# A change to a kernel

A Trainium2 kernel in raw Bass. Each change is traced through the code before it is run; then its result is given, and at the end why.

## The inputs

From the reference program:

~~~python
kernel_name = 'mk_gps_d2_gnn_r8_e6cf32'
~~~

The reference program's inputs, by name, type and shape:

~~~text
x: float32 [1250, 512]
src: int32 [41250]
dst: int32 [41250]
L0_gnn_Ws_self: float32 [3, 512, 512]
L0_gnn_Ws_neigh: float32 [3, 512, 512]
L0_gnn_bs: float32 [3, 512]
L0_mix_Wq: float32 [512, 512]
L0_mix_Wkv: float32 [1024, 512]
L0_ffn_ln_g: float32 [512]
L0_ffn_ln_b: float32 [512]
L0_ffn_Wq: float32 [512, 512]
L0_ffn_Wk: float32 [512, 512]
L0_ffn_Wv: float32 [512, 512]
L0_ffn_Wo: float32 [512, 512]
L0_ffn_qn_g: float32 [64]
L0_ffn_kn_g: float32 [64]
L0_ffn_gate_W: float32 [512, 8]
L0_ffn_gate_b: float32 [8]
L0_ffn_W1: float32 [8, 512, 256]
L0_ffn_b1: float32 [8, 256]
L0_ffn_W2: float32 [8, 256, 512]
L0_ffn_b2: float32 [8, 512]
L1_gnn_weight: float32 [512, 512]
L1_mix_W_in: float32 [512, 512]
L1_mix_b_in: float32 [512]
L1_mix_Wq: float32 [64, 32]
L1_mix_Wk: float32 [64, 32]
L1_mix_Wv: float32 [64, 64]
L1_mix_W_out: float32 [512, 512]
L1_mix_b_out: float32 [512]
L1_ffn_router_w: float32 [512, 8]
L1_ffn_w1: float32 [8, 512, 256]
L1_ffn_b1: float32 [8, 256]
L1_ffn_w2: float32 [8, 256, 512]
L1_ffn_b2: float32 [8, 512]
~~~

## The kernel

This version passes the check below. Parts that the changes do not touch are left out, as marked.

~~~python
from contextlib import ExitStack
import numpy as np
import concourse.bass as bass
from concourse import mybir
F32 = mybir.dt.float32
F32R = mybir.dt.float32r
BF16 = mybir.dt.bfloat16
I32 = mybir.dt.int32
I16 = mybir.dt.int16
ALU = mybir.AluOpType
ACT = mybir.ActivationFunctionType
AX = mybir.AxisListType
N = 1250
D = 512
P = 125
T = N // P
# ... lines 17 to 29 left out
class Chip:
    def __init__(self, nc, ctx):
        def sb(name, shape, dt):
            return ctx.enter_context(nc.sbuf_tensor(name, shape, dt))
# ... lines 34 to 38 left out
        self.ident = sb("ident", [128, 128], F32)
# ... lines 40 to 47 left out
        self.ps = ctx.enter_context(nc.psum_tensor("ps", [128, 8, 512], F32))
    def semaphore(self, name):
# ... lines 50 to 57 left out
class Edges:
    def __init__(self, nc, ctx):
        def sb(name, shape, dt):
            return ctx.enter_context(nc.sbuf_tensor(name, shape, dt))
# ... lines 62 to 75 left out
def stage_codes(c, m, x, src, dst):
# ... lines 77 to 80 left out
    wbase, low, high, meets = (m.marks[:, k, :] for k in range(4))
    marks = m.marks[:, 4:6, :].rearrange("p a w -> p (a w)")
    ends = m.few[0:2 * WINDOWS, 5:6]
    last, first, rows, before, bases, ones = (m.line[:, k, :] for k in range(6))
    loaded_x, loaded_e, const, iota, step, turned, maxed = map(c.semaphore, (
# ... lines 86 to 89 left out
    with nc.Block() as block:
        @block.sync
        def _(sp):
            sp.dma_start(m.ends[:, 0, :], src.rearrange("(s e) -> s e", s=SUPERS)).then_inc(loaded_e, 16)
            sp.dma_start(m.ends[:, 1, :], dst.rearrange("(s e) -> s e", s=SUPERS)).then_inc(loaded_e, 16)
            sp.dma_start(c.x[0:P], x.rearrange("(t p) d -> p t d", p=P)).then_inc(loaded_x, 16)
            sp.wait_ge(loaded_x, 16)
        @block.gpsimd
        def _(pool):
            nc.gpsimd.memset(c.ident[:], 0.0).then_inc(const, 1)
# ... lines 100 to 113 left out
        def _(v):
# ... lines 115 to 133 left out
            v.wait_ge(turned, 6)
# ... lines 135 to 137 left out
            v.wait_ge(turned, 7)
            nc.vector.tensor_reduce(ends, c.ps[0:2 * WINDOWS, 6, 0:SUPERS], AX.X, ALU.max).then_inc(maxed, 1)
            link(nc.vector.memset(ones, 1.0))
            v.wait_ge(turned, 8)
# ... lines 142 to 156 left out
        def _(pe):
            pe.wait_ge(const, 5)
            for k in range(6):
                pe.wait_ge(step, LOCAL if k < 3 else CODE)
                of = (local if k < 3 else code).rearrange("p (j e) -> p j e", j=SUB)
                nc.tensor.transpose(c.ps[0:P, k, 0:SUPERS], of[:, k % 3, :], c.ident[0:SUPERS, 0:SUPERS]).then_inc(turned, 1)
            pe.wait_ge(step, MARKS)
            nc.tensor.transpose(c.ps[0:2 * WINDOWS, 6, 0:SUPERS], marks, c.ident[0:SUPERS, 0:SUPERS]).then_inc(turned, 1)
            pe.wait_ge(maxed, 1)
            nc.tensor.transpose(c.ps[0:1, 7, 0:2 * WINDOWS], ends, c.ident[0:2 * WINDOWS, 0:2 * WINDOWS]).then_inc(turned, 1)
NORMAL_AT = 12
def stage_adjacency(c, m, nat):
    nc = c.nc
    minus_mean, squares, inverse, shift = (c.small[0:P, k:k + T] for k in range(0, 4 * T, T))
    hot, used, window_done, window_free, local_pool, local_act, squared, kept, moments, inverted = map(c.semaphore, (
        "hot", "used", "window_done", "window_free", "local_pool", "local_act", "squared", "kept", "moments", "inverted"))
    def bounds(engine, w):
        both = engine.value_load(m.bounds[0:1, 0, w:w + 1], min_val=0, max_val=512 * CHUNKS - 1)
        made = engine.value_load(m.bounds[0:1, 1, w:w + 1], min_val=0, max_val=(CHUNKS + PAD) * (WINDOWS + 1))
        return (engine.snap(both >> 9).with_bounds(min_val=0, max_val=CHUNKS - SUB), engine.snap(both & 511).with_bounds(min_val=SUB, max_val=CHUNKS + PAD), made)
    with nc.Block() as block:
        @block.gpsimd
        def _(pool):
            for k in range(CHUNKS + PAD):
                if k % 6:
                    nc.gpsimd.tensor_scalar(m.local_hot[:, k, :], m.iota[:, 0:P], m.lcol[:, k:k + 1], None,
                                            ALU.is_equal).then_inc(local_pool, 2 if k % 6 == 1 else 1)
        @block.vector
        def _(v):
            for w in range(WINDOWS):
                first, end, made = bounds(v, w)
                with v.Fori(first, end, STRIDE * SUB) as r:
                    for j in range(STRIDE * SUB):
                        v.wait_ge(used, made + r + (j + 1))
                        nc.vector.tensor_scalar(m.code_hot[:, j, :], m.iota[:], m.gcol[:, bass.ds(r + j, 1)],
                                                float(-W * w), ALU.subtract, ALU.is_equal).then_inc(hot, 1)
# ... lines 193 to 219 left out
        def _(act):
# ... lines 221 to 236 left out
            nc.scalar.activation(squares, squares, ACT.Sqrt, scale=1.0 / D, bias=c.eps[0:P, :]).then_inc(moments, 2)
            for w in range(WINDOWS):
# ... lines 239 to 241 left out
                nc.scalar.activation(m.counts[:, w % 3],
                                     c.ps[0:P, w % 8, 0:W].rearrange("p (d t) -> p t d", t=T),
                                     ACT.Copy).then_inc(window_free, 1)
# ... lines 245 to 250 left out
        def _(sp):
            for w in range(WINDOWS):
                sp.wait_ge(window_free, w + 1)
                if w:
                    sp.wait_ge(kept, 16 * w)
                sp.dma_start(c.adj[0:P, :, w * (W // T):(w + 1) * (W // T)].bitcast(F32), m.counts[:, w % 3]).then_inc(kept, 16)
            sp.wait_ge(kept, 16 * WINDOWS)
def load_all(block, loads, loaded):
    @block.sync
    def _(sp):
        for to, of in loads:
            sp.dma_start(to, of).then_inc(loaded, 16)
        if loads:
            sp.wait_ge(loaded, 16 * len(loads))
# ... lines 265 to 270 left out
def stage_layernorm(c, nat, to, gains=None, loads=(), twice=False, taken=False):
# ... lines 272 to 276 left out
    with ExitStack() as s:
        stats_done, moments, shifted, rooted, inverted, loaded, normal, made, copied, low_done, scaled = map(c.semaphore, (
            "stats_done", "moments", "shifted", "rooted", "inverted", "loaded", "normal", "made", "copied", "low_done", "scaled"))
        block = s.enter_context(nc.Block())
# ... lines 281 to 283 left out
        def _(act):
# ... lines 285 to 289 left out
            for g, (t0, n, k) in enumerate(tiles):
                act.wait_ge(made, g + 1)
                here, ps = to[0][:, k, t0 * P:(t0 + n) * P], c.ps[:, g % 8, 0:n * P]
                if gains is None:
                    nc.scalar.activation(here, ps, ACT.Copy).then_inc(copied, 1)
# ... lines 295 to 297 left out
        def _(pe):
            for g, (t0, n, k) in enumerate(tiles):
                pe.wait_ge(normal, t0 + n)
                if g >= 8:
                    pe.wait_ge(copied if len(to) == 1 else low_done, g - 7)
                for j in range(n):
                    ins = nc.tensor.transpose(c.ps[:, g % 8, j * P:(j + 1) * P], nat[0:P, t0 + j, 128 * k:128 * k + 128],
                                              c.ident[0:P, 0:P])
                ins.then_inc(made, 1)
        @block.vector
        def _(v):
# ... lines 309 to 330 left out
            for t in range(T):
                nc.vector.tensor_scalar(nat[0:P, t, :], of[0:P, t, :], mv[:, t, 0:1], inverse[:, t:t + 1],
                                        ALU.subtract, ALU.mult).then_inc(normal, 1)
            if len(to) == 2:
                for g, (t0, n, k) in enumerate(tiles):
                    v.wait_ge(copied, g + 1)
                    cols = slice(t0 * P, (t0 + n) * P)
                    nc.vector.tensor_tensor(to[1][:, k, cols], c.ps[:, g % 8, 0:n * P], to[0][:, k, cols].bitcast(F32),
                                            ALU.subtract).then_inc(low_done, 1)
def tiles_on_tensor(c, tiles, loads=(), only_vector=False):
    nc = c.nc
    with ExitStack() as s:
        made, scalar_out, vector_out, scalar_step, vector_step, loaded = map(c.semaphore, (
            "made", "scalar_out", "vector_out", "scalar_step", "vector_step", "loaded"))
        block = s.enter_context(nc.Block())
        @block.sync
        def _(sp):
            for to, of in loads:
                sp.dma_start(to, of).then_inc(loaded, 16)
            if loads:
                sp.wait_ge(loaded, 16 * len(loads))
# ... lines 352 to 368 left out
        def copies(engine, first, step, out):
# ... lines 370 to 374 left out
            for g in range(first, len(tiles), 1 if only_vector else 2):
                engine.wait_ge(made, g + 1)
                rows, cols, _, copy = tiles[g]
                copy(engine, c.ps[0:rows, g % 8, 0:cols], link).then_inc(out, 1)
        if not only_vector:
            @block.scalar
            def _(act):
                copies(act, 0, scalar_step, scalar_out)
        @block.vector
        def _(v):
            copies(v, 0 if only_vector else 1, vector_step, vector_out)
def is_scalar(engine):
    return engine.engine == mybir.EngineType.Activation
def copy_to(to):
    def copy(e, ps, link):
        return e.activation(to, ps, ACT.Copy) if is_scalar(e) else e.tensor_copy(to, ps)
    return copy
# ... lines 392 to 397 left out
def turned_product(w, of, rows, copy, kc=KC):
# ... lines 399 to 406 left out
def stage_degrees(c, nat, loads):
# ... lines 408 to 410 left out
    with ExitStack() as s:
        v_done, p_done, most_done, loaded, made, copied = map(c.semaphore, ("v_done", "p_done", "most_done", "loaded", "made", "copied"))
        tiles = [(t0, n, k) for t0, n in QUERIES for k in range(KC)]
        block = s.enter_context(nc.Block())
        load_all(block, loads, loaded)
        @block.scalar
        def _(act):
            for g, (t0, n, k) in enumerate(tiles):
                act.wait_ge(made, g + 1)
                nc.scalar.activation(c.xt[:, k, t0 * P:(t0 + n) * P], c.ps[:, 6 + g % 2, 0:n * P], ACT.Copy).then_inc(copied, 1)
# ... lines 421 to 496 left out
        def _(pool):
            for ap in aps:
                nc.gpsimd.memset(ap, value)
def stage_linear_quotients(c, qt, kv, tmp):
# ... lines 501 to 503 left out
    with ExitStack() as s:
        made, step, quotient, added = map(c.semaphore, ("made", "step", "quotient", "added"))
        block = s.enter_context(nc.Block())
        @block.tensor
        def _(pe):
            for t in range(T):
                if t >= 4:
                    pe.wait_ge(quotient, t - 3)
                for p in range(4):
                    ins = nc.tensor.matmul(banks[t % 4][:, p // 2, p % 2, :], qt[:, p, t * P:t * P + P], kv[:, p, :],
                                           start=True, stop=True)
                ins.then_inc(made, 1)
        @block.vector
        def _(v):
            link = chain(v, step)
            for t in range(T):
# ... lines 520 to 523 left out
                if t >= 4:
                    v.wait_ge(added, t - 3)
# ... lines 526 to 531 left out
        def _(pool):
            for t in range(T):
                pool.wait_ge(quotient, t + 1)
                x = c.x[0:P, t, :]
                nc.gpsimd.tensor_tensor(x, x, tmp[0:P, t % 4, :], ALU.add).then_inc(added, 1)
def stage_elu(c, tiles, tmp):
    nc = c.nc
    with ExitStack() as s:
        made, low, exped, out = map(c.semaphore, ("made", "low", "exped", "out"))
        block = s.enter_context(nc.Block())
        @block.tensor
        def _(pe):
            for g, (rows, cols, parts, _) in enumerate(tiles):
                if g >= 8:
                    pe.wait_ge(out, g - 7)
                for k, (l, r) in enumerate(parts):
                    ins = nc.tensor.matmul(c.ps[0:rows, g % 8, 0:cols], l, r, start=(k == 0), stop=(k == len(parts) - 1))
                ins.then_inc(made, 1)
        @block.scalar
        def _(act):
            for g, (rows, cols, _, to) in enumerate(tiles):
                act.wait_ge(low, g + 1)
                t = tmp[0:rows, g % 4, 0:cols]
                nc.scalar.activation(t, t, ACT.Exp).then_inc(exped, 1)
        @block.vector
        def _(v):
            for g in range(len(tiles) + 2):
                if g < len(tiles):
                    rows, cols, _, to = tiles[g]
# ... lines 561 to 563 left out
                    nc.vector.tensor_scalar(tmp[0:rows, g % 4, 0:cols], c.ps[0:rows, g % 8, 0:cols], 0.0, None,
                                            ALU.min).then_inc(low, 1)
                if g >= 2:
                    rows, cols, _, to = tiles[g - 2]
                    v.wait_ge(exped, g - 1)
                    nc.vector.scalar_tensor_tensor(to, c.ps[0:rows, (g - 2) % 8, 0:cols], 0.0,
                                                   tmp[0:rows, (g - 2) % 4, 0:cols], ALU.max, ALU.add).then_inc(out, 1)
def counted_sum(nc, ps, counts, parts, flip, exact, before=()):
# ... lines 572 to 575 left out
        ins = nc.tensor.matmul(ps, as_type(l), as_type(r), start=(k == 0), stop=(k == len(pairs) - 1))
# ... lines 577 to 583 left out
def stage_aggregate(c, of_t, to_t, u, b, w, loads, first):
# ... lines 585 to 587 left out
    with ExitStack() as s:
        made, mult, added, out, loaded, degrees = map(c.semaphore, ("made", "mult", "added", "out", "loaded", "degrees"))
        block = s.enter_context(nc.Block())
# ... lines 591 to 605 left out
        def _(v):
# ... lines 607 to 612 left out
            for g, (m, c0, n) in enumerate(tiles):
# ... lines 614 to 622 left out
                nc.vector.tensor_tensor(t, t, c.ps[:, 2 * (g % 4) + 1, 0:n], ALU.add).then_inc(added, 1)
        @block.scalar
        def _(act):
            if first:
                act.wait_ge(degrees, 3)
                nc.scalar.activation(c.out_n[0:P, :], c.out_n[0:P, :], ACT.Sqrt).then_inc(degrees, 1)
            for g, (m, c0, n) in enumerate(tiles):
                act.wait_ge(added, g + 1)
                nc.scalar.activation(to_t[:, m, c0:c0 + n], scratch[:, g % 2, 0:n], ACT.Relu,
                                     bias=b[:, m:m + 1]).then_inc(out, 1)
def stage_aggregate_natural(c, of_t, u, b_all, w):
    nc = c.nc
    with ExitStack() as s:
        made, step, out, taken = map(c.semaphore, ("made", "step", "out", "taken"))
        block = s.enter_context(nc.Block())
# ... lines 638 to 664 left out
def stage_split_product(c, of_t, w, u, scale=None, loads=()):
    nc = c.nc
    with ExitStack() as s:
        made, high, low, scaled, loaded = map(c.semaphore, ("made", "high", "low", "scaled", "loaded"))
        block = s.enter_context(nc.Block())
        load_all(block, loads, loaded)
        @block.tensor
        def _(pe):
            for t in range(T):
                if t >= 8:
                    pe.wait_ge(low, t - 7)
                for k in range(KC):
                    ins = nc.tensor.matmul(c.ps[0:P, t % 8, :], of_t[:, k, t * P:t * P + P], w[:, k, :], start=(k == 0),
                                           stop=(k == KC - 1))
                ins.then_inc(made, 1)
        @block.scalar
        def _(act):
            for t in range(T):
                act.wait_ge(made, t + 1)
                if scale is None:
                    nc.scalar.activation(u[0:P, 0, t, :], c.ps[0:P, t % 8, :], ACT.Copy).then_inc(high, 1)
                else:
                    value = c.scratch[0:P, t % 2, :]
                    if t >= 2:
                        act.wait_ge(low, t - 1)
                    nc.scalar.activation(value, c.ps[0:P, t % 8, :], ACT.Copy, scale=scale[:, t:t + 1]).then_inc(scaled, 1)
                    act.wait_ge(scaled, t + 1)
                    nc.scalar.activation(u[0:P, 0, t, :], value, ACT.Copy).then_inc(high, 1)
        @block.vector
        def _(v):
            for t in range(T):
                v.wait_ge(high, t + 1)
                value = c.ps[0:P, t % 8, :] if scale is None else c.scratch[0:P, t % 2, :]
                nc.vector.tensor_tensor(u[0:P, 1, t, :], value, u[0:P, 0, t, :].bitcast(F32), ALU.subtract).then_inc(low, 1)
def stage_turn_counts(c, rev, staged):
# ... lines 700 to 703 left out
    with ExitStack() as s:
        made, scalar_out, vector_out, placed0, placed1, placed2, placed3 = map(c.semaphore, (
            "made", "scalar_out", "vector_out", "placed0", "placed1", "placed2", "placed3"))
        placed = (placed0, placed1, placed2, placed3)
        block = s.enter_context(nc.Block())
        @block.tensor
        def _(pe):
            for g, (i, t0, n) in enumerate(tiles):
                if g >= 8:
                    pe.wait_ge(vector_out if g % 2 else scalar_out, (g - 8) // 2 + 1)
                for k in range(n):
                    ins = nc.tensor.transpose(c.ps[0:P, g % 8, k * P:(k + 1) * P], adj[:, t0 + k, P * i:P * i + P],
                                              c.ident[0:P, 0:P])
                ins.then_inc(made, 1)
        @block.scalar
        def _(act):
            for g in range(0, len(tiles), 2):
                n = tiles[g][2] * P
                act.wait_ge(made, g + 1)
                if g >= 4:
                    act.wait_ge(placed[g % 4], 16 * (g // 4))
                nc.scalar.activation(staged[:, g % 4, 0:n], c.ps[0:P, g % 8, 0:n], ACT.Copy).then_inc(scalar_out, 1)
        @block.vector
        def _(v):
            for g in range(1, len(tiles), 2):
                n = tiles[g][2] * P
                v.wait_ge(made, g + 1)
                if g >= 4:
                    v.wait_ge(placed[g % 4], 16 * (g // 4))
                nc.vector.tensor_copy(staged[:, g % 4, 0:n], c.ps[0:P, g % 8, 0:n]).then_inc(vector_out, 1)
        @block.sync
        def _(sp):
            for g, (i, t0, n) in enumerate(tiles):
                sp.wait_ge(vector_out if g % 2 else scalar_out, g // 2 + 1)
                sp.dma_start(rev[:, i, t0 * P:(t0 + n) * P].bitcast(F32), staged[:, g % 4, 0:n * P]).then_inc(placed[g % 4], 16)
            for k in range(4):
                sp.wait_ge(placed[k], 16 * uses[k])
def stage_graph_product(c, rev, u):
    nc = c.nc
    with ExitStack() as s:
        made, step, out = map(c.semaphore, ("made", "step", "out"))
        block = s.enter_context(nc.Block())
        @block.tensor
        def _(pe):
            def program(exact):
                for g in range(T):
                    if g >= 8:
                        pe.wait_ge(out, g - 7)
                    own = [(c.ident_r[:, 0:P], u[0:P, part, g, :]) for part in range(2)]
                    counted_sum(nc, c.ps[0:P, g % 8, :], [rev[:, t, g * P:g * P + P] for t in range(T)],
                                [[u[0:P, part, t, :] for t in range(T)] for part in range(2)], False, exact, own).then_inc(made, 1)
            by_counts(c, pe, program)
        @block.vector
        def _(v):
            for g in range(T):
                v.wait_ge(made, g + 1)
                if g >= 2:
                    v.wait_ge(out, g - 1)
                value = c.scratch[0:P, g % 2, :]
                nc.vector.tensor_scalar(value, c.ps[0:P, g % 8, :], c.out_n[0:P, g:g + 1], 0.0, ALU.mult,
                                        ALU.max).then_inc(step, 1)
                v.wait_ge(step, g + 1)
                x = c.x[0:P, g, :]
                nc.vector.tensor_tensor(x, x, value, ALU.add).then_inc(out, 1)
# ... lines 768 to 775 left out
QUERIES = [(0, 4), (4, 4), (8, 2)]
def stage_attention_constants(c, m, kg, loads):
    nc = c.nc
    with ExitStack() as s:
        zeroed, loaded = (c.semaphore(n) for n in ("zeroed", "loaded"))
        block = s.enter_context(nc.Block())
        load_all(block, loads, loaded)
        @block.gpsimd
        def _(pool):
            nc.gpsimd.memset(m.blockones, 0.0).then_inc(zeroed, 1)
            nc.gpsimd.memset(m.mask_n, 0.0).then_inc(zeroed, 1)
            nc.gpsimd.memset(m.mask_t, 0.0).then_inc(zeroed, 1)
            pool.wait_ge(zeroed, 3)
# ... lines 789 to 795 left out
        def _(v):
            nc.vector.tensor_copy(m.identb, c.ident[0:P, 0:P])
            v.wait_ge(zeroed, 3)
            nc.vector.memset(m.blockones[0:64, 0:64], 1.0)
            nc.vector.memset(m.blockones[64:128, 64:128], 1.0)
            nc.vector.tensor_copy(m.one, c.ones[0:P, 0:2])
            nc.vector.tensor_scalar(kg, kg, 8.0, None, ALU.mult)
            for par in range(2):
                nc.vector.tensor_scalar(m.ops[64:65, par, 3, :], c.ones[64:65, 0:1].to_broadcast([1, N]), -1.0, None,
                                        ALU.mult)
class Attention:
    def __init__(self, nc, ctx):
        def sb(name, shape, dt=F32):
            return ctx.enter_context(nc.sbuf_tensor("attention_" + name, shape, dt))
        self.ops = sb("ops", [128, 2, 4, N], F32R)
        self.split = sb("split", [128, 2, 2, N], F32R)
# ... lines 812 to 840 left out
def stage_attention(c, m, vh, gains, wq, wk, ot):
    nc = c.nc
    with ExitStack() as s:
        (loaded, projected, taken, squared, summed, rooted, inverted, united, high, low, placed0, placed1, scored, maxed,
         peaked, diag, rowed, levelled, turned, exped, weighed, divided, sides, high0, high1) = map(c.semaphore, (
# ... lines 846 to 849 left out
        block = s.enter_context(nc.Block())
        def rows(h):
# ... lines 852 to 861 left out
        def _(sp):
            def load(p):
                for to, of in m.loads(p, wk, wq):
                    sp.dma_start(to, of).then_inc(loaded, 16)
            def place(h):
                if h >= 2:
                    sp.wait_ge(weighed, STEPS * (h - 1))
                r, o = rows(h), m.ops[:, h % 2]
                for to, z in ((o[0:64, 1], 0), (o[0:64, 2], 1)):
                    sp.wait_ge(high, 6 * (h // 2) + 3 * (z + 1))
                    sp.dma_start(to.bitcast(F32), m.split[r, z, 0, :].bitcast(F32)).then_inc(high_placed[h % 2], 16)
                sp.wait_ge(low, 6 * (h // 2 + 1))
                for to, z, part in ((o[0:64, 0], 1, 0), (o[64:128, 0], 1, 1), (o[64:128, 1], 0, 0), (o[0:64, 3], 0, 1)):
                    sp.dma_start(to.bitcast(F32), m.split[r, z, part, :].bitcast(F32)).then_inc(placed[h % 2], 16)
            load(1)
            for h in range(HEADS):
                place(h)
                if h % 2 == 0 and 2 <= h // 2 + 1 < PAIRS:
                    sp.wait_ge(projected, 6 * (h // 2))
                    load(h // 2 + 1)
            for par in range(2):
                sp.wait_ge(placed[par], 64 * PAIRS)
                sp.wait_ge(high_placed[par], 32 * PAIRS)
        @block.tensor
        def _(pe):
# ... lines 887 to 934 left out
            def turned_scores(at):
# ... lines 936 to 951 left out
                ins.then_inc(turned, 1)
# ... lines 953 to 990 left out
        def _(act):
            def square(p, j):
# ... lines 993 to 997 left out
                if 6 * p + j >= 2:
                    act.wait_ge(low, 6 * p + j - 1)
                nc.scalar.activation(m.unit[j % 2][:, 0:n], c.ps[:, raw_bank(p, j), 0:n], ACT.Copy).then_inc(taken, 1)
# ... lines 1001 to 1005 left out
            def take_high(p, j):
# ... lines 1007 to 1012 left out
                nc.scalar.activation(m.split[:, z, 0, c0:c0 + n], m.unit[j % 2][:, 0:n], ACT.Copy).then_inc(high, 1)
            def level(h, b):
# ... lines 1015 to 1018 left out
                nc.scalar.activation(m.ops[64:65, h % 2, 2, c0:c0 + n], c.ps[0:1, 4 + (h + b) % 2, 0:n],
                                     ACT.Copy).then_inc(levelled, 1)
            def exp(at):
                q, i0, ni, j = TURNS[at % STEPS]
                w = (i0 + ni) * P - max(i0, j) * P
                act.wait_ge(turned, at + 1)
# ... lines 1025 to 1053 left out
        def _(v):
# ... lines 1055 to 1064 left out
            def take_low(p, j):
                z, c0, n = tiles[j]
                v.wait_ge(high, 6 * p + j + 1)
# ... lines 1068 to 1071 left out
                nc.vector.tensor_tensor(m.split[:, z, 1, c0:c0 + n], m.unit[j % 2][:, 0:n], m.split[:, z, 0, c0:c0 + n].bitcast(F32),
                                        ALU.subtract).then_inc(low, 1)
# ... lines 1074 to 1123 left out
def stage_gate(c, logits, coef):
# ... lines 1125 to 1127 left out
    with ExitStack() as s:
        step, exped = (c.semaphore(n) for n in ("step", "exped"))
        block = s.enter_context(nc.Block())
        @block.vector
        def _(v):
            link = chain(v, step)
            link(nc.vector.tensor_reduce(red[:, 0, :], logits, AX.X, ALU.max))
            link(nc.vector.tensor_tensor(coef, logits, red[:, 0, :].unsqueeze(2).to_broadcast(s8), ALU.subtract))
            v.wait_ge(exped, 1)
            link(nc.vector.tensor_reduce(red[:, 1, :], coef, AX.X, ALU.add))
            link(nc.vector.reciprocal(red[:, 2, :], red[:, 1, :]))
            link(nc.vector.tensor_tensor(coef, coef, red[:, 2, :].unsqueeze(2).to_broadcast(s8), ALU.mult))
        @block.scalar
        def _(act):
            act.wait_ge(step, 2)
            nc.scalar.activation(coef, coef, ACT.Exp).then_inc(exped, 1)
CAPACITY = 512
def stage_route(c, logits, coef, work):
# ... lines 1146 to 1148 left out
    expert, left, same, key, one, two, both, slots, keep, spare = (f[:, k] for k in range(10))
# ... lines 1150 to 1153 left out
    with ExitStack() as s:
        consts, step, counted, exped = map(c.semaphore, ("consts", "step", "counted", "exped"))
        block = s.enter_context(nc.Block())
        @block.gpsimd
        def _(pool):
            nc.gpsimd.iota(expert, [[0, T], [1, 8]], base=0, channel_multiplier=0,
                           allow_small_or_imprecise_dtypes=True).then_inc(consts, 1)
            nc.gpsimd.memset(upper, 1.0).then_inc(consts, 1)
            pool.wait_ge(consts, 2)
            nc.gpsimd.affine_select(out=upper, in_=upper, compare_op=ALU.is_gt, fill=0.0, base=0,
                                    pattern=[[1, P]], channel_multiplier=-1).then_inc(consts, 1)
# ... lines 1165 to 1196 left out
        def _(act):
            act.wait_ge(step, 5 + 3 + 5 + 2)
            nc.scalar.activation(e, d, ACT.Exp).then_inc(exped, 1)
        @block.tensor
        def _(pe):
            pe.wait_ge(step, 5 + 3 + 5 + 1)
            flat = both.rearrange("p t e -> p (t e)")
            nc.tensor.matmul(c.ps[0:P, 0, 0:80], upper, flat, start=True, stop=True)
            nc.tensor.matmul(c.ps[0:P, 1, 0:80], c.ones[0:P, 0:P], flat, start=True, stop=True).then_inc(counted, 1)
class Experts:
# ... lines 1207 to 1209 left out
        self.coef = self.sb("coef", [P, T, 8])[:, :, :]
        self.b1 = self.sb("b1", [128, 20])[:, :]
    def sb(self, part, shape, dt=F32):
        return self.ctx.enter_context(self.nc.sbuf_tensor(f"{self.name}_{part}", shape, dt))
    def place(self):
        self.split = self.sb("split", [128, 2, 2, 2 * KC * 256], F32R)
# ... lines 1216 to 1224 left out
        ins = nc.tensor.matmul(ps, l, r, start=(k == 0), stop=(k == len(pairs) - 1))
    return ins
def stage_experts(c, y, m, w1_d, w2_d):
# ... lines 1228 to 1232 left out
    with ExitStack() as s:
        names = ("loaded0", "loaded1", "split_high", "split_low", "hid_made", "gelued", "hid_high", "hid_low", "eo_made",
                 "eo_out", "biased")
        (loaded0, loaded1, split_high, split_low, hid_made, gelued, hid_high, hid_low, eo_made, eo_out,
         biased) = map(c.semaphore, names)
        loaded = (loaded0, loaded1)
        block = s.enter_context(nc.Block())
        @block.sync
        def _(sp):
            with sp.Fori(1, 4) as i:
                for par in range(2):
                    sp.wait_ge(split_low, i * 4 + 2 * (par - 1))
                    for to, of in m.loads(i * 2 + par, par, w1_d, w2_d):
                        sp.dma_start(to, of).then_inc(loaded[par], 16)
        @block.gpsimd
        def _(pool):
            with pool.Fori(0, 4) as i:
                for par in range(2):
                    for k, half in enumerate(halves):
                        pool.wait_ge(split_high, i * 4 + (2 * par + k + 1))
                        nc.gpsimd.tensor_tensor(m.split[:, par, 1, half], m.raw[:, par, half], m.split[:, par, 0, half].bitcast(F32),
                                                ALU.subtract).then_inc(split_low, 1)
        @block.tensor
        def _(pe):
            with pe.Fori(0, 4) as i:
                for par in range(2):
                    e = i * 2 + par
                    pe.wait_ge(split_low, i * 4 + (2 * par + 1))
                    for q, (f, c0, n) in enumerate(tiles):
# ... lines 1262 to 1273 left out
        def _(act):
# ... lines 1275 to 1278 left out
            with act.Fori(0, 4) as i:
                for par in range(2):
# ... lines 1281 to 1283 left out
                    for half in halves:
                        nc.scalar.activation(m.split[:, par, 0, half], m.raw[:, par, half], ACT.Copy).then_inc(split_high, 1)
                    bias = m.b1[:, 16 + 2 * par:18 + 2 * par]
                    nc.scalar.activation(bias, m.b1[:, bass.ds(e * 2, 2)], ACT.Copy).then_inc(biased, 1)
                    act.wait_ge(biased, e + 1)
                    for q, (f, c0, n) in enumerate(tiles):
# ... lines 1290 to 1294 left out
                        nc.scalar.activation(m.hid[:, 0, f, c0:c0 + n], m.gelu[:, q % 2, 0:n], ACT.Copy).then_inc(hid_high, 1)
        @block.vector
        def _(v):
            v.sem_inc(eo_out, 5)
            v.sem_inc(hid_low, 2)
            with v.Fori(0, 4) as i:
                for par in range(2):
                    e = i * 2 + par
                    for q, (f, c0, n) in enumerate(tiles):
                        v.wait_ge(hid_high, e * 6 + (q + 1))
                        nc.vector.tensor_tensor(m.hid[:, 1, f, c0:c0 + n], m.gelu[:, q % 2, 0:n],
                                                m.hid[:, 0, f, c0:c0 + n].bitcast(F32), ALU.subtract).then_inc(hid_low, 1)
                    for t in range(T):
                        v.wait_ge(eo_made, e * T + (2 * T + t + 1))
                        x = c.x[0:P, t, :]
                        nc.vector.scalar_tensor_tensor(x, c.ps[0:P, 3 + t % 5, :], m.coef[:, t, bass.ds(e, 1)], x,
                                                       ALU.mult, ALU.add).then_inc(eo_out, 1)
def add_to_x(c, t, extra=None):
    def copy(v, ps, link):
        x = c.x[0:P, t, :]
        if extra is not None:
            link(v.tensor_tensor(x, x, extra, ALU.add))
            link(v.tensor_tensor(x, x, ps, ALU.add))
            return take_moments(c, v, t, link)
        return v.tensor_tensor(x, x, ps, ALU.add)
    return copy
def split_tiles_on_tensor(c, tiles, loads=()):
    nc = c.nc
    with ExitStack() as s:
        made, high_done, low_done, loaded = map(c.semaphore, ("made", "high_done", "low_done", "loaded"))
        block = s.enter_context(nc.Block())
        load_all(block, loads, loaded)
        @block.tensor
        def _(pe):
            for g, (rows, cols, make, _, _) in enumerate(tiles):
                if g >= 8:
                    pe.wait_ge(low_done, g - 7)
                make(c.ps[0:rows, g % 8, 0:cols]).then_inc(made, 1)
        @block.scalar
        def _(act):
            for g, (rows, cols, _, high, _) in enumerate(tiles):
                act.wait_ge(made, g + 1)
                nc.scalar.activation(high, c.ps[0:rows, g % 8, 0:cols], ACT.Copy).then_inc(high_done, 1)
        @block.vector
        def _(v):
            for g, (rows, cols, _, high, low) in enumerate(tiles):
                v.wait_ge(high_done, g + 1)
                nc.vector.tensor_tensor(low, c.ps[0:rows, g % 8, 0:cols], high.bitcast(F32), ALU.subtract).then_inc(low_done, 1)
def product_split(c, w, of, y):
    def make(m, c0, n):
        def on(ps):
            for k in range(KC):
                ins = c.nc.tensor.matmul(ps, w[:, k, 128 * m:128 * m + 128], of[:, k, c0:c0 + n], start=(k == 0), stop=(k == KC - 1))
            return ins
        return on
    return [(128, n, make(m, c0, n)) + tuple(part[:, m, c0:c0 + n] for part in y) for m in range(KC) for c0, n in COLS]
def mixture(c, name, make_y, gate_w, gate_b, b1, w1, b2, w2, route, after=()):
    nc = c.nc
    with ExitStack() as ctx:
        m = Experts(nc, ctx, name)
        split_y = m.sb("y", [128, 2, KC, N], F32R)
        y = [split_y[:, part] for part in range(2)]
# ... lines 1357 to 1363 stand in the diff
            c.recycle()
            small = [(gw[:], gate_w.rearrange("(k p) e -> p k e", p=128)), (m.b1[:, 0:16], b1.rearrange("e (f p) -> p (e f)", p=128)),
                     (b2_sb, b2)]
            if gate_b is not None:
                small.append((gb, gate_b.rearrange("(e o) -> e o", o=1)))
            with ExitStack() as within:
                make_y(within, y, small + m.loads(0, 0, w1, w2) + m.loads(1, 1, w1, w2))
            stage_split(c, gw[:], gw_split)
            tiles_on_tensor(c, [(8, n, [(gw_split[:, i, k, :], y[j][:, k, c0:c0 + n]) for k in range(KC) for i, j in ((0, 0), (0, 1), (1, 0))],
                                 copy_to(lt[:, c0:c0 + n]) if gate_b is None else biased_to(lt[:, c0:c0 + n], gb)) for c0, n in COLS], after)
            tiles_on_tensor(c, [(P, 80, ("turn", [lt[:, t * P:t * P + P] for t in range(T)]),
                                 copy_to(logits.rearrange("p t e -> p (t e)")))])
            if route:
# ... lines 1377 to 1387 stand in the diff
        high = c.semaphore("high")
        block = s.enter_context(nc.Block())
        @block.vector
        def _(v):
            nc.vector.tensor_copy(to[:, 0], of).then_inc(high, 1)
            v.wait_ge(high, 1)
            nc.vector.tensor_tensor(to[:, 1], of, to[:, 0].bitcast(F32), ALU.subtract)
def stage_queries_and_values(c, xm, wqv, qn, vn, ke):
    nc = c.nc
    r = c.small[:, 0:8]
    tiles = [(t, m) for t in range(T) for m in range(KC)]
    with ExitStack() as s:
        made, scalar_out, vector_out, step, exped = map(c.semaphore, ("made", "scalar_out", "vector_out", "step", "exped"))
        block = s.enter_context(nc.Block())
        @block.tensor
        def _(pe):
            for g, (t, m) in enumerate(tiles):
                if g >= 8:
                    pe.wait_ge(vector_out if g % 2 else scalar_out, (g - 8) // 2 + 1)
                nc.tensor.matmul(c.ps[0:P, g % 8, 0:192], xm[:, m, t * P:t * P + P], wqv, start=True, stop=True).then_inc(made, 1)
        @block.scalar
        def _(act):
            for g, (t, m) in enumerate(tiles):
                if g % 2:
                    continue
                if g == 8:
                    act.wait_ge(step, 2)
                    for j in range(2):
                        nc.scalar.activation(ke[:, j, :], ke[:, j, :], ACT.Exp, bias=r[:, 2 + j:3 + j],
                                             accum_out=r[:, 4 + j:5 + j]).then_inc(exped, 1)
                act.wait_ge(made, g + 1)
                nc.scalar.activation(qn[:, t, 64 * m:64 * m + 64], c.ps[0:P, g % 8, 0:64], ACT.Copy)
                nc.scalar.activation(vn[0:P, t, 128 * m:128 * m + 128], c.ps[0:P, g % 8, 64:192], ACT.Copy).then_inc(scalar_out, 1)
        @block.vector
        def _(v):
# ... lines 1423 to 1425 left out
            for g, (t, m) in enumerate(tiles):
# ... lines 1427 to 1436 left out
def stage_keys_and_queries(c, q, ke, kn, vn, kvb):
# ... lines 1438 to 1441 left out
    with ExitStack() as s:
        step, exped, turned, copied, made = map(c.semaphore, ("step", "exped", "turned", "copied", "made"))
        block = s.enter_context(nc.Block())
        @block.tensor
        def _(pe):
            for t in range(T):
                if t >= 6:
                    pe.wait_ge(copied, t - 5)
                for j in range(2):
                    ins = nc.tensor.transpose(c.ps[0:P, t % 6, 128 * j:128 * j + 128], ke[:, j, t * P:t * P + P], c.ident[:, :])
                ins.then_inc(turned, 1)
# ... lines 1453 to 1460 left out
        def _(act):
            for t in range(T):
                act.wait_ge(turned, t + 1)
                nc.scalar.activation(kn[:, t, :], c.ps[0:P, t % 6, 0:256], ACT.Copy).then_inc(copied, 1)
            act.wait_ge(step, 2)
            nc.scalar.activation(q, q, ACT.Exp).then_inc(exped, 1)
            for j in range(2):
                act.wait_ge(made, j + 1)
                for h in range(4):
                    nc.scalar.activation(kvb[32 * h:32 * h + 32, j, 64 * h:64 * h + 64],
                                         c.ps[32 * h:32 * h + 32, 6 + j, 64 * h:64 * h + 64], ACT.Copy)
        @block.vector
        def _(v):
            link = chain(v, step)
            link(nc.vector.tensor_reduce(r[:, 0, :], g, AX.X, ALU.max))
            link(nc.vector.tensor_tensor(g, g, wide(r[:, 0, :]), ALU.subtract))
            v.wait_ge(exped, 1)
            link(nc.vector.tensor_reduce(r[:, 1, :], g, AX.X, ALU.add))
            link(nc.vector.reciprocal(r[:, 2, :], r[:, 1, :]))
            link(nc.vector.tensor_tensor(g, g, wide(r[:, 2, :]), ALU.mult))
def stage_l1_mix(c, a, wk, wqv, b_in, qn, kn):
# ... lines 1482 to 1490 left out
    tiles_on_tensor(c, turned_product(c.w[:, 1], c.xt, D, lambda m, cols: biased_to(xm[:, m, cols], b_in[:, m:m + 1])),
                    [weight(c, 0, a["L1_mix_W_out"]), (b_out, a["L1_mix_b_out"].partition_broadcast(P))])
    tiles_on_tensor(c, [(128, n, [(wk[:, k, :], xm[:, 2 * g + k, c0:c0 + n]) for k in range(2)],
# ... lines 1494 to 1497 left out
    tiles_on_tensor(c, [(128, n * P, ("turn", [qn[:, t, 128 * g:128 * g + 128] for t in range(t0, t0 + n)]),
                         copy_to(qt[:, g, t0 * P:(t0 + n) * P])) for g in range(2) for t0, n in QUERIES])
# ... lines 1500 to 1504 left out
        ctx.enter_context(nc.allow_non_contiguous_dma(reason="bias and gain vectors of 512 values, by feature"))
# ... lines 1506 to 1516 left out
def layer0_graph(c, a):
    nc = c.nc
    with ExitStack() as ctx:
        def sb(within, name, shape, dt=F32):
            return within.enter_context(nc.sbuf_tensor("graph_" + name, shape, dt))
# ... lines 1522 to 1533 left out
        with ExitStack() as second:
            ha = c.nat[:].rearrange("p t d -> p (t d)")[:, 0:KC * N].rearrange("p (k n) -> p k n", k=KC)
            hb = sb(second, "hb", [128, KC, N])
            u = sb(second, "u", [128, 2, T, D], F32R)
            c.scratch = sb(second, "scratch", [128, 2, 418])
            b_all = sb(second, "b_all", [P, D])[:, :]
# ... lines 1540 to 1552 left out
def layer0_attention(c, a):
    nc = c.nc
    with ExitStack() as ctx:
        c.recycle()
        c.xt = ctx.enter_context(nc.sbuf_tensor("ffn_xt", [128, KC, N], F32))
        kept = nc.dram_tensor("kept_x", (N, D), F32, kind="Internal").ap().rearrange("(t p) d -> p t d", p=P)
        qg, kg = c.gain[:, 8:9], c.gain[:, 9:10]
        ot = c.x[:].rearrange("p t d -> p (t d)")[:, 0:KC * N].rearrange("p (k n) -> p k n", k=KC)
        with ExitStack() as inner:
            vh = inner.enter_context(nc.sbuf_tensor("ffn_v", [128, T, PAIRS * 192], F32))
            split_v = vh[:].rearrange("p t (a b d) -> p t a b d", a=PAIRS, b=3)
            with ExitStack() as first:
                c.nat = first.enter_context(nc.sbuf_tensor("ffn_nat", [128, T, D], F32))
                c.w = first.enter_context(nc.sbuf_tensor("ffn_w", [128, 1, KC, D], F32))
# ... lines 1567 to 1573 left out
                def to_v(t):
                    def copy(e, ps, link):
                        to, of = split_v[0:P, t, :, 0:3:2, :], ps.rearrange("p (a b d) -> p a b d", a=PAIRS, b=2)
                        return e.activation(to, of, ACT.Copy) if is_scalar(e) else e.tensor_copy(to, of)
                    return copy
                tiles_on_tensor(c, natural_product(c.xt, c.w[:, 0], to_v), [(kept, c.x[0:P])])
            with ExitStack() as second:
# ... lines 1581 to 1588 left out
    def outputs(stack, y, loads):
        w = stack.enter_context(nc.sbuf_tensor("ffn_wo", [128, KC, D], F32))
        tiles_on_tensor(c, [], [(w[:], a["L0_ffn_Wo"].rearrange("(k p) n -> p k n", p=128))])
# ... lines 1592 to 1594 left out
def layer1(c, a):
    nc = c.nc
    with ExitStack() as ctx:
        def sb(within, name, shape, dt=F32):
            return within.enter_context(nc.sbuf_tensor("layer1_" + name, shape, dt))
        c.recycle()
        c.xt = sb(ctx, "xt", [128, KC, N])
        c.w = sb(ctx, "w", [128, 2, KC, D])
        wk, wqv, b_in = sb(ctx, "wk", [128, 2, 128])[:, :, :], sb(ctx, "wqv", [128, 192])[:, :], sb(ctx, "b_in", [128, 4])[:, :]
        heads = [(b_in, column(a["L1_mix_b_in"]))]
        for h in range(2):
            rows = slice(64 * h, 64 * h + 64)
            for k in range(2):
                heads.append((wk[rows, k, 64 * k + 32 * h:64 * k + 32 * h + 32], a["L1_mix_Wk"]))
            heads.append((wqv[rows, 32 * h:32 * h + 32], a["L1_mix_Wq"]))
            heads.append((wqv[rows, 64 + 64 * h:128 + 64 * h], a["L1_mix_Wv"]))
        memsets(c, [wk, wqv])
        with ExitStack() as first:
            c.nat = sb(first, "norm", [128, T, D])
            stage_layernorm(c, c.nat, [c.xt], None, [weight(c, 0, a["L1_gnn_weight"])])
        with ExitStack() as second:
            rev = sb(second, "rev", [P, T, N], F32R)
            u = sb(second, "u", [128, 2, T, D], F32R)
            c.scratch = sb(second, "scratch", [128, 4, 512])
            stage_turn_counts(c, rev, c.scratch[0:P])
            c.recycle()
            stage_split_product(c, c.xt, c.w[:, 0], u, c.out_n[0:P, :], [weight(c, 1, a["L1_mix_W_in"])] + heads)
            stage_graph_product(c, rev, u)
        c.big, c.nat = sb(ctx, "big", [128, 14000]), sb(ctx, "nat", [128, T, D])
        with ExitStack() as third:
            stage_l1_mix(c, a, wk, wqv, b_in, sb(third, "qn", [P, T, 256])[:, :, :], sb(third, "kn", [P, T, 256])[:, :, :])
    def normalised(stack, y, loads):
        nat = stack.enter_context(nc.sbuf_tensor("mix1_nat", [128, T, D], F32))
        stage_layernorm(c, nat, y, None, loads, False, True)
    mixture(c, "mix1", normalised, a["L1_ffn_router_w"], None, a["L1_ffn_b1"],
            a["L1_ffn_w1"], a["L1_ffn_b2"], a["L1_ffn_w2"], True)
def finish(c, out):
    nc = c.nc
    with ExitStack() as s:
        stored = c.semaphore("stored")
# ... lines 1635 to 1642 stand in the diff
    nc = bacc.Bacc("TRN2", target_bir_lowering=False, num_devices=1)
    arrays, aps = {}, {}
    for name, value in inputs.items():
        a = np.ascontiguousarray(value)
        arrays["in_" + name] = a
        aps[name] = nc.dram_tensor("in_" + name, a.shape, mybir.dt.from_np(a.dtype), kind="ExternalInput").ap()
    out = nc.dram_tensor("out", (N, D), F32, kind="ExternalOutput").ap()
    build(nc, aps, out)
    return run_bass_kernel_spmd(nc, [arrays], core_ids=[0]).results[0]["out"]
~~~

## The check

Each version is built for the chip and then run in the instruction-level simulator with its race detector on. The run must end, and the outputs must be finite and agree with the reference within bounds. A version can fail by a data race, a semaphore race, a deadlock, NaN or inf, wrong values, a read of memory that it has not written, or a refusal by the build. The simulator fills memory that was never written with NaN and refuses most reads of bytes that still belong to an earlier tile.

## Change 1, to the kernel above

~~~diff
--- before.py
+++ after.py
@@ -1357,7 +1357,8 @@
         with ExitStack() as gate:
             def sb(part, shape, dt=F32):
                 return gate.enter_context(nc.sbuf_tensor(f"{name}_{part}", shape, dt))
-            lt, coef_t, logits = sb("lt", [8, N])[:, :], sb("coef_t", [8, N])[:, :], sb("logits", [P, T, 8])[:, :, :]
+            lt, logits = sb("lt", [8, N])[:, :], sb("logits", [P, T, 8])[:, :, :]
+            weights_k, biases_k = sb("weights_k", [72, N], F32R), sb("biases_k", [72, D], F32R)
             gw, gb, b2_sb = sb("gw", [128, KC, 8]), sb("gb", [8, 1])[:, :], sb("b2", [8, D])[:, :]
             gw_split = sb("gw_split", [128, 2, KC, 8], F32R)
             work = sb("work", [128, 1900])
@@ -1377,11 +1378,58 @@
                 stage_route(c, logits, m.coef, work)
             else:
                 stage_gate(c, logits, m.coef)
-            tiles_on_tensor(c, [(8, n * P, ("turn", [m.coef[:, t, :] for t in range(t0, t0 + n)]),
-                                 copy_to(coef_t[:, t0 * P:(t0 + n) * P])) for t0, n in QUERIES])
-            tiles_on_tensor(c, [(P, D, [(coef_t[:, t * P:t * P + P], b2_sb)], add_to_x(c, t)) for t in range(T)], only_vector=True)
+            stage_weighted_biases(c, m.coef, b2_sb, weights_k, biases_k)
         m.place()
         stage_experts(c, y, m, w1, w2)
+def stage_weighted_biases(c, coef, b2, weights_k, biases_k):
+    nc = c.nc
+    high, low, again = slice(0, 8), slice(64, 72), slice(32, 40)
+    with ExitStack() as s:
+        zeroed, turned, split, high_done, low_done, made, added = map(c.semaphore, (
+            "zeroed", "turned", "split", "high_done", "low_done", "made", "added"))
+        block = s.enter_context(nc.Block())
+        @block.gpsimd
+        def _(pool):
+            nc.gpsimd.memset(biases_k[:].bitcast(F32), 0.0).then_inc(zeroed, 1)
+            nc.gpsimd.memset(weights_k[:].bitcast(F32), 0.0).then_inc(zeroed, 1)
+        @block.tensor
+        def _(pe):
+            for q, (t0, n) in enumerate(QUERIES):
+                for k in range(n):
+                    ins = nc.tensor.transpose(c.ps[0:8, q, k * P:(k + 1) * P], coef[:, t0 + k, :], c.ident[0:P, 0:P])
+                ins.then_inc(turned, 1)
+            pe.wait_ge(split, 3)
+            for t in range(T):
+                pe.wait_ge(low_done, min(t // 4 + 1, 3))
+                pe.wait_ge(high_done, 2 * min(t // 4 + 1, 3))
+                if t >= 5:
+                    pe.wait_ge(added, t - 4)
+                nc.tensor.matmul(c.ps[0:P, 3 + t % 5, :], weights_k[:, t * P:t * P + P], biases_k[:, :], start=True,
+                                 stop=True).then_inc(made, 1)
+        @block.scalar
+        def _(act):
+            act.wait_ge(zeroed, 2)
+            for q, (t0, n) in enumerate(QUERIES):
+                act.wait_ge(turned, q + 1)
+                cols = slice(t0 * P, (t0 + n) * P)
+                nc.scalar.activation(weights_k[high, cols], c.ps[0:8, q, 0:n * P], ACT.Copy).then_inc(high_done, 1)
+                nc.scalar.activation(weights_k[again, cols], c.ps[0:8, q, 0:n * P], ACT.Copy).then_inc(high_done, 1)
+        @block.vector
+        def _(v):
+            v.wait_ge(zeroed, 2)
+            nc.vector.tensor_copy(biases_k[high, :], b2).then_inc(split, 1)
+            nc.vector.tensor_copy(biases_k[low, :], b2).then_inc(split, 1)
+            v.wait_ge(split, 1)
+            nc.vector.tensor_tensor(biases_k[again, :], b2, biases_k[high, :].bitcast(F32), ALU.subtract).then_inc(split, 1)
+            for q, (t0, n) in enumerate(QUERIES):
+                v.wait_ge(high_done, 2 * q + 2)
+                cols = slice(t0 * P, (t0 + n) * P)
+                nc.vector.tensor_tensor(weights_k[low, cols], c.ps[0:8, q, 0:n * P], weights_k[high, cols].bitcast(F32),
+                                        ALU.subtract).then_inc(low_done, 1)
+            for t in range(T):
+                v.wait_ge(made, t + 1)
+                x = c.x[0:P, t, :]
+                nc.vector.tensor_tensor(x, x, c.ps[0:P, 3 + t % 5, :], ALU.add).then_inc(added, 1)
 def stage_split(c, of, to):
     nc = c.nc
     with ExitStack() as s:
@@ -1635,8 +1683,10 @@
         block = s.enter_context(nc.Block())
         @block.sync
         def _(sp):
-            sp.dma_start(out.rearrange("(t p) d -> p t d", p=P), c.x[0:P]).then_inc(stored, 16)
-            sp.wait_ge(stored, 16)
+            rows = out.rearrange("(t p) d -> p t d", p=P)
+            sp.dma_start(rows[0:112], c.x[0:112]).then_inc(stored, 16)
+            sp.dma_start(rows[112:P], c.x[112:P]).then_inc(stored, 16)
+            sp.wait_ge(stored, 32)
 def kernel(**inputs):
     import concourse.bacc as bacc
     from concourse.bass_utils import run_bass_kernel_spmd
~~~

### Trace

1. Hunks in order.
 - `mixture`, allocations: `coef_t` [8, N] goes. `weights_k` [72, N] and `biases_k` [72, D], both F32R, come into the `gate` stack.
 - `mixture`, calls: two `tiles_on_tensor` calls (turn `m.coef`, then multiply by `b2_sb` and add to x) become `stage_weighted_biases`.
 - The new stage: banks 0 to 2 for transposes, 3 to 7 for products; semaphores zeroed, turned, split, high_done, low_done, made, added; engines Pool, PE, ACT, DVE.
 - `finish`: one store becomes two, rows 0:112 and 112:125, with the final wait at 32.

2. Names. Does anything still read `coef_t`? The mixture lines are printed between the kernel text and the diff; the only uses of `coef_t` were in the two removed calls. `b2_sb` stays and is loaded through `small` in `make_y`. `weights_k` and `biases_k` are handles, indexed as `weights_k[high, cols]` and `biases_k[:, :]`, both two-dimensional. The removed calls carried no loads; `after` belongs to the earlier call and remains.

3. Space and semaphores. Out: 1250*4 = 5000 B per partition. In: 5000 + 2048 B. Growth is 2048 B during the gate stack only, which closes before `m.place()`. The full total cannot be formed from the printed lines. Each removed call took six semaphores, so twelve were requested; seven are requested now, so pressure falls.

4. First writes. `biases_k` rows are written at 0:8, 32:40, 64:72, while the matmul reads all 72 rows. Are rows 8:32 and 40:64 ever written? Pool runs `memset(biases_k[:].bitcast(F32), 0.0)` and the same for `weights_k`, covering all 72 rows and all columns. The read of unwritten bytes does not arise. The operands are SBUF, legal for Pool, which touches no PSUM here.

5. Order of memset against the later writes. ACT and DVE both begin with `wait_ge(zeroed, 2)`. The value 2 is the total of the two memsets, so it means both done, whichever Q7 core finishes when. PE never waits on `zeroed`; it waits `split` 3, `high_done` and `low_done`, each of which follows an engine that waited for zeroed 2. Ordered transitively.

6. Transposes. `c.ps[0:8, q, k * P:(k + 1) * P]` from `coef[:, t0 + k, :]` [125, 8] with a 125 identity gives [8, 125]. For q=0, t0=0, n=4: 500 columns in bank 0; q=1: 500 in bank 1; q=2: 250 in bank 2. Each is under 512. Only the last transpose of a group increments `turned`; the Trainium skill states that matmuls complete in program order, so turned = q+1 covers all n. Each group is one bank and nothing accumulates, so the flag clearing is harmless.

7. ACT and DVE on the same PSUM bank. ACT waits turned q+1, then makes two copies out of bank q, to rows 0:8 and 32:40, each incrementing `high_done`. DVE waits `high_done` 2q+2: 2, 4, 6. ACT's queue is strict FIFO and its increments come in order, so 2q+2 means both reads of bank q are finished. While DVE reads bank 0, ACT can only be in bank 1 and PE in bank 1, 2 or later. Can PE and ACT share bank 1? ACT enters only at turned 2, after PE's last write there. No collision.

8. DVE's own chain. Two copies of `b2`, to rows 0:8 and 64:72, each raise `split`. Then `v.wait_ge(split, 1)` and the subtraction reads rows 0:8. Could the second copy's increment satisfy 1 before the first copy is done? Both are on DVE, a strict FIFO, so the first copy's increment is the first; the wait is sound. The low loop reads `weights_k[high]` after ACT's high_done, a cross-engine wait. The subtraction's two SBUF inputs both start at partition 0, so the different-quadrant hang does not apply; the low step has one PSUM and one SBUF input, within the one-PSUM limit. Output starts at 32 and 64 with 8 rows are aligned to quadrants.

9. Algebra. Row blocks pair as: 0:8 high weight with high bias; 64:72 low weight with high bias (`biases_k[low]` is a copy of b2, rounded on write); 32:40 high weight again with `b2 - high`. The sum is hh + lh + hl, missing only low times low. The weight for `again` is the same rounded copy of the same PSUM data as `high`. Zero rows add zero. The slices are named crosswise, but the pairing is right.

10. Products. t=0: low_done >= 1, high_done >= 2, so columns 0:500 are ready, reading 0:125. t=3 reads 375:500, still group 0. t=4: low_done 2, high_done 4, columns 500:625. t=7 ends at 1000. t=8: min(3,3)=3, high_done 6, columns 1000:1250. Exact totals are 3 and 6, so nothing waits beyond what arrives. ACT and DVE write later columns while PE reads earlier ones; bytes are disjoint. Shapes: K=72, M=125, N=512, one bank, both operands F32R.

11. Bank reuse 3 to 7. t=5 uses bank 3 and waits `added` 1, the add of t=0; t=9 uses bank 7 and waits 5, the add of t=4. DVE's add waits made t+1. Can this cycle? DVE reaches the adds after its low loop, which needs ACT only; ACT needs PE's transposes and Pool's memsets; PE needs split 3 and low_done before its products. DVE's first copies need only zeroed. PE's later waits at t=5 need an add already enabled by made 1. No cycle.

12. `x` update: `x = x + ps` for distinct t, each on DVE, one SBUF and one PSUM input. No two adds touch the same x bytes. The experts stage follows in its own Block, as the earlier adds also preceded it. How a Block closes is not printed, but `coef` written last on DVE by `stage_gate` is read by PE across the same boundary in the base.

13. F32R bytes written through a F32 view: could the build object to the memset? In the base, `to.bitcast(F32)` DMAs fill `m.ops`, which is F32R, so the view is admitted there; zero needs no rounding. A builder check specific to memset is not shown either way.

14. `finish`. Rows 0:112 and 112:125 tile 125 partitions without overlap; partitions come from dim 0 on both the SBUF and DRAM views. The two stores share `stored`, but the only wait is for 32, the full total, so partial counts from the other DMA cannot satisfy it.

15. Forecast. No fault was met. The riskiest new access is PE reading all 72 rows of `weights_k` and `biases_k`; it is closed by the two full memsets behind `wait_ge(zeroed, 2)` together with `pe.wait_ge(split, 3)`, `low_done` and `high_done`. Remaining risk is 2 KiB of space and a builder rule about F32R. The version is expected to pass.

Verdict before the run: it passes the check (chance of passing: 88 in 100).

### Result

The version passed the check. It also gave the right result on a Trainium2 chip.

## Why change 1 passed

A near version failed with a data race:

~~~text
PsumBankConflict: PSUM bank conflict (core 0): DVE READ(ps) and the earlier Activation READ(ps) both use PSUM bank 0, partitions 0-31, and nothing orders them: the earlier instruction is Activation instruction #609 and engine DVE is only synchronized with Activation instructions through #608.
Prior Instruction I-14656 : ACT Activation out=[dt.float32r@mix0_weights_k_set+40000:[[1250, 8], [1, 500]]] in=[dt.float32@ps_set:[[4096, 8], [1, 500]], 0, 1, 0] func=ActivationFunctionType.Copy  update:S[high_done_169]++1
[cut]
~~~

From that version to this one:

~~~diff
--- before.py
+++ after.py
@@ -1423,5 +1423,5 @@
             nc.vector.tensor_tensor(biases_k[again, :], b2, biases_k[high, :].bitcast(F32), ALU.subtract).then_inc(split, 1)
             for q, (t0, n) in enumerate(QUERIES):
-                v.wait_ge(high_done, 2 * q + 1)
+                v.wait_ge(high_done, 2 * q + 2)
                 cols = slice(t0 * P, (t0 + n) * P)
                 nc.vector.tensor_tensor(weights_k[low, cols], c.ps[0:8, q, 0:n * P], weights_k[high, cols].bitcast(F32),
~~~

The place most easily broken is PSUM bank 0 (then 1 and 2), which two engines read. For each `q`, ACT makes two copies out of `c.ps[0:8, q, 0:n * P]`, into `weights_k[high, cols]` and `weights_k[again, cols]`, and each adds 1 to `high_done`. DVE then reads the same bank in the low subtraction.

The data needed by that subtraction is complete after the first copy: it reads `weights_k[high, cols]`, not `again`. The second copy matters only because it still reads the bank. `v.wait_ge(high_done, 2 * q + 2)` gives 2, 4, 6, so both ACT reads of bank `q` are over.

The near version waited `2 * q + 1`. Its message says so: DVE is synchronized "only" through Activation #608, while #609, writing `mix0_weights_k_set+40000`, still reads bank 0, partitions 0-31. The offset fits `again`: row 32 times 1250 is 40000.

The rule comes from the message and from the Trainium skill's PSUM page: two engines on one bank and 32-partition quadrant collide, reads against reads included. The near version on a chip: not run.

The trace in hindsight. The forecast was right. Step 7 decided it: it recounted 2, 4, 6 and concluded that both ACT reads of the bank are finished, the very wait that the near version weakened. One sentence of step 7 is false: while DVE reads bank 0, ACT need not be in bank 1, since it waits only on `turned` and may already be in bank 2; the conclusion stands, because ACT is past bank 0 either way. Step 13 left a doubt about a memset through an F32 view of F32R tiles, and step 3 a space total that could not be formed; the build accepted both. Step 12 rested partly on how a Block closes, which is not printed; the pass shows no race there.

To carry over. When a second engine reads a PSUM bank after several reads by another, check that its wait counts every one of those reads, not just the one that produces its operand.
